# A change to a kernel

A Trainium2 kernel in raw Bass. Each change is traced through the code before it is run; then its result is given, and at the end why.

## The inputs

From the reference program:

~~~python
kernel_name = 'mk_adj_ffn_d1_adj_r2_4be098'
~~~

The reference program's inputs, by name, type and shape:

~~~text
x: float32 [8, 1024, 128]
adj: float32 [8, 1024, 1024]
L0_gnn_W_t: float32 [128, 128]
L0_gnn_b_t: float32 [128]
L0_gnn_W_h: float32 [128, 128]
L0_gnn_theta: float32 [128, 128]
L0_ffn_Wg: float32 [8, 128]
L0_ffn_bg: float32 [8]
L0_ffn_W1: float32 [8, 512, 128]
L0_ffn_b1: float32 [8, 512]
L0_ffn_W2: float32 [8, 128, 512]
L0_ffn_b2: float32 [8, 128]
~~~

## The kernel

This version passes the check below. Parts that the changes do not touch are left out, as marked.

~~~python
from contextlib import ExitStack
import concourse.bass as bass
from concourse import mybir
F32 = mybir.dt.float32
BF16 = mybir.dt.bfloat16
I32 = mybir.dt.int32
U32 = mybir.dt.uint32
ALU = mybir.AluOpType
ACT = mybir.ActivationFunctionType
AX_X = mybir.AxisListType.X
P = 128
EPS = 1e-5
DEG_EPS = 1e-6
def build(nc, x, x_t, adj_t, weights, b_gate, b_router, w1b_t, w2_t, b2, out):
    B, _, TD = x.shape
    D = P
    T = TD // D
    N = P * T
    NE = b_router.shape[1]
    H = w2_t.shape[1] // NE
    HC = H // P
    WB = H + HC
    K = 2
    TOK = B * N
    G = 2
# ... lines 26 to 29 left out
    GROWS = NE * REG
    SPARE = NE
# ... lines 32 to 34 left out
    ROW = D + 2
    GN = 3 * D
    R = 8
# ... lines 38 to 40 left out
    HALF = T // 2
    QT = 4
    routed = nc.dram_tensor("routed", (G * GROWS + SPARE * P, ROW), F32, kind="Internal").ap()
    expert_out = nc.dram_tensor("expert_out", (K * TOK + (G * NE + SPARE) * P, D), F32, kind="Internal").ap()
    expert_out_kb = expert_out[0:K * TOK, :].rearrange("(k b p t) d -> k b p (t d)", k=K, b=B, p=P)
    with ExitStack() as ctx:
        def sb(name, shape, dt=F32):
            return ctx.enter_context(nc.sbuf_tensor(name, shape, dt))
        def ps(name, shape):
            return ctx.enter_context(nc.psum_tensor(name, shape, F32))
        def sem(name):
            return ctx.enter_context(nc.semaphore(name))
        w_raw = sb("w_raw", [P, GN + NE])
        w_centred_sb = sb("w_centred_sb", [P, GN + NE])
        w_gnn_sb, wg_sb = w_centred_sb[:, 0:GN], w_centred_sb[:, GN:GN + NE]
        b_gate_sb = sb("b_gate_sb", [P, D])
        b_router_sb = sb("b_router_sb", [P, NE])
        w2_sb = sb("w2_sb", [P, NE * H])
        ident = sb("ident", [P, P])
        ones_f = sb("ones_f", [P, P])
# ... lines 61 to 67 stand in the diff
        f_hom = sb("f_hom", [P, T, D])
        het_gate = sb("het_gate", [P, 2, T, 2 * D])
        col_sum = sb("col_sum", [P, N])
# ... lines 71 to 82 stand in the diff
        top = sb("top", [P, T, 8])
        top_at = sb("top_at", [P, T, 8], U32)
        top_f = sb("top_f", [P, K, T])
        chosen = sb("chosen", [P, K, T, NE])
        picked = sb("picked", [P, T, NE], BF16)
        place = sb("place", [P, T, NE])
        place_k = sb("place_k", [P, K, T, NE])
# ... lines 90 to 102 left out
        b2_sb = in_adj(1, NE * D)
        y_in = in_adj(1, 2 * K * TD).rearrange("p (s k n) -> p s k n", s=2, k=K)
# ... lines 105 to 108 left out
        y_b = in_adj(0, 2 * D).rearrange("p (s n) -> p s n", s=2)
        y_out = in_adj(0, R * D).rearrange("p (s n) -> p s n", s=R)
# ... lines 111 to 129 left out
        proj_ps = bank[4:6]
        w_sum_ps = bank[7][:, 0:GN + NE]
        gate_ps = bank[6][:, 0:T * NE]
        deg_ps = bank[4][:, GN:GN + T]
        rank_ps, total_ps = bank[7][:, 0:T * NE], bank[7][:, 128:128 + NE]
        s_const = sem("s_const")
        s_wexp = sem("s_wexp")
        s_bias = sem("s_bias")
        x_loaded = [sem(f"x_loaded{i}") for i in range(2)]
        x_t_loaded = [sem(f"x_t_loaded{i}") for i in range(2)]
        adj_loaded = [[sem(f"adj_loaded{i}_{q}") for q in range(QT)] for i in range(2)]
        adj_used = sem("adj_used")
# ... lines 142 to 149 stand in the diff
        deg_summed, deg_read, norm_ready = sem("deg_summed"), sem("deg_read"), sem("norm_ready")
        projected, proj_read = sem("projected"), sem("proj_read")
        gate_biased, gate_ready = sem("gate_biased"), sem("gate_ready")
        hom_ready, hom_read = sem("hom_ready"), sem("hom_read")
        x1_ready = sem("x1_ready")
        z_ready, z_negated, exp_ready = sem("z_ready"), sem("z_negated"), sem("exp_ready")
        x2n_ready = sem("x2n_ready")
        gated, scores_ready, gaps_ready = sem("gated"), sem("scores_ready"), sem("gaps_ready")
        x1_kept = sem("x1_kept")
        picked_ready, ranked, ranks_read = sem("picked_ready"), sem("ranked"), sem("ranks_read")
        p_exp_ready = sem("p_exp_ready")
# ... lines 161 to 167 stand in the diff
        rt_loaded = [sem(f"rt_loaded{i}") for i in range(R)]
        w1_loaded = [sem(f"w1_loaded{i}") for i in range(R)]
        rt_turned, rt_t_ready = sem("rt_turned"), sem("rt_t_ready")
        h_ready = [sem("h_ready_act"), sem("h_ready_dve")]
        h_t_ready = [sem("h_t_ready_act"), sem("h_t_ready_dve")]
        y_ready, y_biased, y_scaled = sem("y_ready"), sem("y_biased"), sem("y_scaled")
        returned = [sem(f"returned{i}") for i in range(R)]
# ... lines 175 to 177 left out
        assert P == D, "a tile's table entry tab_e serves rows of w1b_t and columns of b2_sb"
# ... lines 179 to 195 left out
        def cols(at, n):
            return bass.ds(at, n)
        @block.sync
        def _(sp):
            def load_rows(b, par):
                sp.dma_start(x1[:, cols(b * TD, TD)], x[bass.ds(b, 1), :, :].rearrange("b p n -> (b p) n")
                             ).then_inc(x_loaded[par], 16)
            def load_turned(b, par):
                if not isinstance(b, int) or b >= 2:
                    sp.wait_ge(projected, T * (b - 1))
                sp.dma_start(x_t_sb[:, par, :], x_t[bass.ds(b, 1), :, :].rearrange("b p n -> (b p) n")
                             ).then_inc(x_t_loaded[par], 16)
            def load_adj(b, par):
                for q in range(QT):
                    if not isinstance(b, int) or b >= 2:
# ... lines 211 to 218 left out
            load_turned(0, 0)
            load_rows(1, 1)
            load_adj(1, 1)
            load_turned(1, 1)
            sp.dma_start(w2_sb[:, :], w2_t).then_inc(s_wexp, 16)
            sp.wait_ge(spares_ready, 1)
            for j in range(SPARE):
                sp.dma_start(routed[G * GROWS + j * P:G * GROWS + (j + 1) * P, :], pad_rows[:, j, :]
                             ).then_inc(spares_written, 16)
            with sp.Fori(1, B // 2) as r:
                for par in range(2):
                    load_rows(2 * r + par, par)
                    load_turned(2 * r + par, par)
                    load_adj(2 * r + par, par)
            def entries(tab, at, n, most):
                return nc.values_load_multi_w_load_instructions(
                    tab[0:1, cols(at, n)], engines=(mybir.EngineType.SP,), min_val=0, max_val=most,
                    skip_runtime_bounds_check_because="the table's entries lie in these bounds for any routing"
                )[1]
            def write_pads(g):
                sp.wait_ge(pads_ready, g + 1)
                sp.wait_ge(pad_at_ready, g + 1)
                ends = entries(pad_at[:, g, :], 0, NE, G * GROWS - P)
                for e in range(NE):
                    sp.dma_start(routed[bass.ds(ends[e], P), :], pad_rows[:, e, :]).then_inc(pads_written, 16)
            def load_turn(i):
                rows = entries(tab_row, R * i, R, G * GROWS + (SPARE - 1) * P)
                experts = entries(tab_e, R * i, R, (NE - 1) * P)
                for s in range(R):
                    if not isinstance(i, int) or i >= 1:
                        sp.wait_ge(y_scaled, R * (i - 1) + s + 1)
                    sp.dma_start(rt[:, s, :], routed[bass.ds(rows[s], P), :]).then_inc(rt_loaded[s], 16)
# ... lines 251 to 257 left out
            def load_y(b, par):
                if not isinstance(b, int) or b >= 2:
# ... lines 260 to 289 left out
            load_turn(TURNS - 1)
            for s in range(R):
                sp.wait_ge(returned[s], 16 * TURNS)
            for b in range(B0, B):
                load_y(b, b % 2)
        @block.gpsimd
        def _(pool):
# ... lines 297 to 303 stand in the diff
            pool.affine_select(out=before[:, :], in_=ones_bf[:, :], compare_op=ALU.is_gt, fill=0.0, base=0,
                               pattern=[[1, P]], channel_multiplier=-1)
            pool.iota(iota_e[:, :], pattern=[[1, NE]], base=0, channel_multiplier=0,
                      allow_small_or_imprecise_dtypes=True)
            pool.iota(next_row[:, 0:NE], pattern=[[REG, NE]], base=0, channel_multiplier=0,
                      allow_small_or_imprecise_dtypes=True)
            pool.iota(tile_iota[:, :], pattern=[[1, max(GT)]], base=0, channel_multiplier=0,
# ... lines 311 to 313 left out
            pool.memset(pad_rows[:, :, :], 0.0).then_inc(pool_chain, 1)
            pool.memset(upto[:, :, :], 0.0).then_inc(pool_chain, 1)
            pool.wait_ge(pool_chain, 4)
            for e in range(NE):
                pool.memset(upto[:, e, 0:e + 1], 1.0)
            pool.iota(pad_rows[:, :, D:D + 1].bitcast(I32), pattern=[[P, NE], [0, 1]], base=K * TOK + G * NE * P,
                      channel_multiplier=1).then_inc(spares_ready, 1)
            for par in range(2):
                last = pool.iota(payload[:, par, :, :, D:D + 1].bitcast(I32), pattern=[[TOK, K], [1, T], [0, 1]], base=(par - 2) * N,
                                 channel_multiplier=T)
# ... lines 324 to 351 stand in the diff
            def scatter(b, par, which, first=False):
                if first:
                    pool.wait_ge(slots_ready, b + 1)
                    held()
                for n in which:
                    k, t = n // T, n % T
                    pool.indirect_dma_start(
                        routed[:, :], bass.IndirectOffsetOnAxis(ap=slot[:, par, k, t:t + 1], axis=0),
                        payload[:, par, k, t, :], None).then_inc(scattered[par], 16)
            def pad_ids(g):
                if g == 0:
                    pool.wait_ge(spares_written, 16 * SPARE)
                else:
                    pool.wait_ge(pads_written, 16 * NE * g)
# ... lines 366 to 386 stand in the diff
            pad_ids(0)
            with pool.Fori(1, B // 2 - 1) as i:
# ... lines 389 to 395 stand in the diff
                held()
                pool.indirect_dma_start(
                    expert_out[:, :], bass.IndirectOffsetOnAxis(ap=dest[:, s:s + 1], axis=0),
                    y_out[:, s, :], None).then_inc(returned[s], 16)
            def late(n):
                b = B - 2 + n // (K * T)
                scatter(b, b % 2, range(n % (K * T), n % (K * T) + 1), first=(n % (K * T) == 0))
# ... lines 403 to 413 left out
        def _(pe):
            def turn_x1(b, par, to=turn_ps):
                for h in range(2):
                    pe.wait_ge(x1_ready, 2 * b + h + 1)
                    for j in range(HALF):
                        m = pe.transpose(to[h][:, j * P:(j + 1) * P], z_sb[:, par, h * HALF + j, :], ident[:, :])
# ... lines 420 to 437 left out
            def degree(b):
                pe.wait_ge(sum_parts, QT * (b + 1))
                for t in range(T):
                    m = pe.matmul(deg_ps[:, t:t + 1], col_sum[:, t * P:(t + 1) * P], ones_f[:, 0:1],
                                  start=True, stop=True)
                m.then_inc(deg_summed, 1)
            def project(b, par, r, tiles):
                if tiles[0] == 0:
                    pe.wait_ge(x_t_loaded[par], 16 * (r + 1))
                    pe.wait_ge(deg_read, b + 1)
                for t in tiles:
                    if not isinstance(b, int) or b * T + t >= 2:
                        pe.wait_ge(proj_read, T * b + t - 1)
                    pe.matmul(proj_ps[t % 2][:, 0:GN], x_t_sb[:, par, t * P:(t + 1) * P], w_gnn_sb,
                              start=True, stop=True).then_inc(projected, 1)
            def aggregate(b, par, h, blocks):
                for c in blocks:
                    if h == 0:
                        pe.wait_ge(proj_read, T * b + c + 1)
                    if c == 0 and (not isinstance(b, int) or b >= 1):
                        pe.wait_ge(hom_read, 2 * (b - 1) + h + 1)
                    for j in range(HALF):
                        at = (c * T + h * HALF + j) * P
                        m = pe.matmul(hom_ps[h][:, j * P:(j + 1) * P], adj_sb[:, par, at:at + P],
                                      f_hom[:, c, :], start=(c == 0 and j == 0), stop=(c == T - 1),
# ... lines 463 to 467 left out
                    if c == T - 1 and h == 1:
                        pe.wait_ge(adj_used, QT * (b + 1))
                        pe.sem_inc(hom_ready, 1)
            def step(b, par, r, prev=True, nxt=True):
                aggregate(b, par, 0, range(0, 4))
                if prev:
                    turn_x1(b - 1, 1 - par)
                aggregate(b, par, 0, range(4, T))
                if prev:
                    router(b - 1)
                aggregate(b, par, 1, range(0, 2))
                if nxt:
                    degree(b + 1)
                aggregate(b, par, 1, range(2, 4))
                if prev:
                    ranks(b - 1)
                for c in range(3, T):
                    if c > 3:
                        aggregate(b, par, 1, range(c, c + 1))
                    if nxt:
                        project(b + 1, 1 - par, r + par, range(c - 3, c - 2))
                if nxt:
# ... lines 490 to 496 left out
            step(0, 0, 0, prev=False)
# ... lines 498 to 502 left out
            step(B - 1, 1, B // 2 - 1, nxt=False)
            def tile_step(i, c):
                tau = R * i + c
                known = isinstance(tau, int)
                t = tau + 2
                if not known or t < TILES:
                    s = (c + 2) % R
                    pe.wait_ge(rt_loaded[s], 16 * (i + (c + 2) // R + 1))
                    pe.transpose(bank[4 + c % 2][:, 0:P], rt[:, s, 0:D], ident[:, :]).then_inc(rt_turned, 1)
                t = tau - 1
                if not known or t >= 0:
                    col = pe.value_load(tab_w2[0:1, cols(t, 1)], min_val=0, max_val=(NE - 1) * H)
# ... lines 515 to 518 left out
                    for j in range(HC):
                        m = pe.matmul(bank[6 + (c + 1) % 2][:, 0:D], h_t[:, (c + 1) % 2, j * P:(j + 1) * P],
                                      w2_sb[:, cols(col + j * D, D)], start=(j == 0), stop=(j == HC - 1))
# ... lines 522 to 549 left out
                    ranks(B - 1)
                if c == 7:
                    pe.wait_ge(slots_ready, B)
            run_tiles(pe, tile_step, -2, beside, (TURN1,), lambda i: pe.wait_ge(tables_ready, 2))
        @block.scalar
        def _(act):
            def turned_evac(b, ps=turn_ps):
                for h in range(2):
# ... lines 558 to 571 stand in the diff
                    if not isinstance(b, int) or b >= 2:
                        act.wait_ge(turned, 2 * (b - 1))
                        act.wait_ge(x1_kept, b - 1)
# ... lines 575 to 581 stand in the diff
                if not isinstance(b, int) or b >= 2:
# ... lines 583 to 589 stand in the diff
                act.activation(payload[:, par, 1, :, 0:D], payload[:, par, 0, :, 0:D], ACT.Copy
                               ).then_inc(copied, 1)
            def keep(b, par):
                act.activation(x1[:, cols(b * TD, TD)], z_sb[:, par, :, :].rearrange("p t d -> p (t d)"), ACT.Copy
                               ).then_inc(x1_kept, 1)
            def gate(b, par):
                act.wait_ge(gate_biased, b + 1)
                g = het_gate[:, par, :, D:2 * D]
                act.activation(g, g, ACT.Tanh, scale=0.5).then_inc(gate_ready, 1)
            def elu_exp(b, par, h):
                sl = slice(h * HALF, (h + 1) * HALF)
                act.wait_ge(z_ready, 2 * b + h + 1)
                act.activation(neg_sb[:, sl, :], z_sb[:, par, sl, :], ACT.Relu, scale=-1.0).then_inc(z_negated, 1)
                act.wait_ge(z_negated, 2 * b + h + 1)
                act.activation(neg_sb[:, sl, :], neg_sb[:, sl, :], ACT.Exp, scale=-1.0).then_inc(exp_ready, 1)
            def prob_exp(b):
# ... lines 606 to 622 stand in the diff
                if nxt:
# ... lines 624 to 629 stand in the diff
            step(2, 0, 1)
            with act.Fori(1, B // 2 - 1) as i:
                step(2 * i + 1, 1, i)
                step(2 * i + 2, 0, i + 1)
            step(B - 1, 1, B // 2 - 1, nxt=False)
            def tile_step(i, c):
                tau = R * i + c
                known = isinstance(tau, int)
                t = tau + 2
                if not known or t < TILES:
                    act.wait_ge(rt_turned, t + 1)
                    act.activation(rt_t[:, c % 2, :], bank[4 + c % 2][:, 0:P], ACT.Copy).then_inc(rt_t_ready, 1)
                t = tau - 1
                if not known or t >= 0:
                    act.wait_ge(y_biased, t + 1)
                    act.activation(y_out[:, (c - 1) % R, :], y_b[:, (c + 1) % 2, :], ACT.Copy,
                                   scale=rt[:, (c - 1) % R, D + 1:D + 2]).then_inc(y_scaled, 1)
                t = tau + 1
                if not known or 0 <= t < TILES:
                    act.wait_ge(h_ready[0], t + 1)
                    for j in range(HC // 2):
                        m = act.activation(h_t[:, (c + 1) % 2, j * P:(j + 1) * P],
                                           bank[2 * ((c + 1) % 2)][:, j * P:(j + 1) * P], ACT.Relu,
                                           bias=w1[:, (c + 1) % R, H + j:H + j + 1])
                    m.then_inc(h_t_ready[0], 1)
            def store(b):
                act.wait_ge(out_ready, b + 1)
                act.dma_start(out[bass.ds(b, 1), :, :].rearrange("b p n -> (b p) n"), x1[:, cols(b * TD, TD)]
# ... lines 658 to 665 left out
            def beside(c):
# ... lines 667 to 676 left out
                if c == 6:
                    keep(B - 1, 1)
# ... lines 679 to 682 left out
        @block.vector
        def _(dve):
            steps = [0]
            def fresh():
                dve.sem_clear(dve_chain)
                steps[0] = 0
            def link(ins):
# ... lines 690 to 703 stand in the diff
                else:
# ... lines 705 to 717 stand in the diff
                dve.wait_ge(adj_loaded[par][q], 16 * (r + 1))
                if q == 0:
                    if not isinstance(b, int) or b >= 1:
                        dve.wait_ge(deg_summed, b)
                    dve.tensor_tensor(col_sum[:, :], a[:, 0, :], a[:, 1, :], ALU.add).then_inc(sum_parts, 1)
                    return
                dve.wait_ge(sum_parts, QT * b + q)
                link(dve.tensor_tensor(col_sum[:, :], col_sum[:, :], a[:, 2 * q, :], ALU.add))
                dve.tensor_tensor(col_sum[:, :], col_sum[:, :], a[:, 2 * q + 1, :], ALU.add).then_inc(sum_parts, 1)
            def gate_bias(b, par):
                dve.wait_ge(proj_read, T * (b + 1))
                g = het_gate[:, par, :, D:2 * D]
                dve.tensor_tensor(g, g, b_gate_sb[:, :].rearrange("p (o d) -> p o d", o=1).broadcast_to((P, T, D)),
# ... lines 731 to 737 stand in the diff
                th = het_gate[:, par, sl, D:2 * D]
                z = z_sb[:, par, sl, :]
                fresh()
                dve.wait_ge(hom_read, 2 * b + h + 1)
                link(dve.tensor_tensor(z, z, het, ALU.subtract))
                dve.wait_ge(gate_ready, b + 1)
                link(dve.scalar_tensor_tensor(z, th, 1.0, z, ALU.add, ALU.mult))
                dve.scalar_tensor_tensor(z, z, 0.5, het, ALU.mult, ALU.add).then_inc(z_ready, 1)
            def residual(b, par, h):
                sl = slice(h * HALF, (h + 1) * HALF)
                z = z_sb[:, par, sl, :]
                zf = z.rearrange("p t d -> p (t d)")
                fresh()
                dve.wait_ge(exp_ready, 2 * b + h + 1)
                link(dve.scalar_tensor_tensor(z, z, 0.0, neg_sb[:, sl, :], ALU.max, ALU.add))
                dve.scalar_tensor_tensor(zf, zf, -1.0, x1[:, cols(b * TD + h * HALF * D, HALF * D)], ALU.add, ALU.add
                                         ).then_inc(x1_ready, 1)
# ... lines 755 to 763 stand in the diff
                                  ALU.add).then_inc(scores_ready, 1)
                dve.wait_ge(pool_const, 1)
                dve.wait_ge(scores_ready, b + 1)
                for t in range(T):
                    last = dve.max(top[:, t, :], scores[:, t, :])
                link(last)
                dve.tensor_tensor(p_exp[:, :], top[:, :, 1], top[:, :, 0], ALU.subtract).then_inc(gaps_ready, 1)
                for t in range(T):
                    last = dve.max_index(top_at[:, t, :], top[:, t, :], scores[:, t, :])
                link(last)
            def choose(b, par):
                link(dve.tensor_copy(top_f[:, :, :], top_at[:, :, 0:K].rearrange("p t k -> p k t")))
                iota4 = iota_e[:, :].rearrange("p (k t e) -> p k t e", k=1, t=1).broadcast_to((P, K, T, NE))
                top4 = top_f[:, :, :].rearrange("p k (t o) -> p k t o", o=1).broadcast_to((P, K, T, NE))
                link(dve.tensor_tensor(chosen[:, :, :, :], iota4, top4, ALU.is_equal))
                dve.tensor_tensor(picked[:, :, :], chosen[:, 0, :, :], chosen[:, 1, :, :], ALU.add
                                  ).then_inc(picked_ready, 1)
                if not isinstance(b, int) or b >= 2:
                    r = (b - par) // 2 if isinstance(b, int) else None
                    dve.wait_ge(scattered[par], 16 * K * T * (r if r is not None else route_r[0]))
                to = payload[:, par, :, :, D:D + 1].bitcast(I32)
                dve.tensor_scalar(to, to, float(2 * N), None, ALU.add)
                dve.wait_ge(p_exp_ready, b + 1)
                link(dve.tensor_scalar(p_sum[:, :], p_exp[:, :], 1.0, None, ALU.add))
                prob = [payload[:, par, k, :, D + 1] for k in range(K)]
                link(dve.reciprocal(prob[0], p_sum[:, :]))
                dve.tensor_tensor(prob[1], p_exp[:, :], prob[0], ALU.mult)
            def place_rows(b, par):
                fresh()
                dve.wait_ge(ranked, b + 1)
                now = next_row[:, cols(b * NE, NE)]
                nr = now.rearrange("p (o e) -> p o e", o=1).broadcast_to((P, T, NE))
                link(dve.tensor_tensor(place[:, :, :], rank_ps.rearrange("p (t e) -> p t e", t=T), nr, ALU.add))
                dve.tensor_tensor(next_row[:, cols((b + 1) * NE, NE)], now, total_ps, ALU.add)
                pl = place[:, :, :].rearrange("p (o t) e -> p o t e", o=1).broadcast_to((P, K, T, NE))
                link(dve.tensor_tensor(place_k[:, :, :, :], chosen[:, :, :, :], pl, ALU.mult))
                link(dve.tensor_reduce(slot_f[:, :, :], place_k[:, :, :, :], AX_X, ALU.add))
                dve.wait_ge(copied, b + 1)
                dve.tensor_scalar(slot[:, par, :, :], slot_f[:, :, :], group_at[:, cols(b, 1)], None, ALU.add
                                  ).then_inc(slots_ready, 1)
            route_r = [None]
            def tile_table(g, parts):
                first, end = [next_row[:, b * NE:(b + 1) * NE] for b in first_batch[g:g + 2]]
                at = group_at[:, first_batch[g]:first_batch[g] + 1]
                iota, reaches = tile_iota[:, 0:GT[g]], reach[:, 0:GT[g], :]
                wide = (P, GT[g], NE)
                mine = slice(first_tile[g], first_tile[g + 1])
                fresh()
                if 0 in parts:
                    dve.wait_ge(slots_ready, first_batch[g + 1])
                    dve.tensor_scalar(pad_at[:, g, :], end, at, None, ALU.add).then_inc(pad_at_ready, 1)
                    link(dve.tensor_tensor(tiles_e[:, :], end, first, ALU.subtract))
                    link(dve.tensor_scalar(count_i[:, :], tiles_e[:, :], float(P - 1), None, ALU.add))
                    link(dve.tensor_scalar(count_i[:, :], count_i[:, :], 7, None, ALU.logical_shift_right))
                    link(dve.tensor_copy(tiles_e[:, :], count_i[:, :]))
                if 1 in parts:
                    link(dve.tensor_tensor(tiles_upto[:, :, :], upto[:, :, :],
                                           tiles_e[:, :].rearrange("p (o f) -> p o f", o=1).broadcast_to((P, NE, NE)),
                                           ALU.mult))
                    link(dve.tensor_reduce(tiles_end[:, :], tiles_upto[:, :, :], AX_X, ALU.add))
                if 2 in parts:
                    link(dve.tensor_tensor(tiles_e[:, :], tiles_e[:, :], tiles_end[:, :], ALU.subtract))
                    link(dve.scalar_tensor_tensor(row_of[:, 0:NE], tiles_e[:, :], float(P), first, ALU.mult, ALU.add))
                    dve.tensor_scalar(row_of[:, NE:NE + 1], tiles_end[:, NE - 1:NE], -float(P), float(G * GROWS),
                                      ALU.mult, ALU.add)
                    link(dve.tensor_scalar(row_of[:, 0:NE], row_of[:, 0:NE], at, None, ALU.add))
                    link(dve.tensor_tensor(row_step[:, :], row_of[:, 1:NE + 1], row_of[:, 0:NE], ALU.subtract))
                if 3 in parts:
                    link(dve.tensor_tensor(reaches, iota.rearrange("p (t o) -> p t o", o=1).broadcast_to(wide),
                                           tiles_end[:, :].rearrange("p (o e) -> p o e", o=1).broadcast_to(wide),
                                           ALU.is_ge))
                if 4 in parts:
                    link(dve.tensor_reduce(tile_e[:, 0:GT[g]], reaches, AX_X, ALU.add))
                if 5 in parts:
                    link(dve.tensor_tensor(reaches, reaches,
                                           row_step[:, :].rearrange("p (o e) -> p o e", o=1).broadcast_to(wide),
                                           ALU.mult))
                if 6 in parts:
                    link(dve.tensor_reduce(tile_row[:, 0:GT[g]], reaches, AX_X, ALU.add))
                if 7 in parts:
                    link(dve.scalar_tensor_tensor(tile_row[:, 0:GT[g]], iota, float(P), tile_row[:, 0:GT[g]],
                                                  ALU.mult, ALU.add))
                    dve.tensor_scalar(tab_w2[:, mine], tile_e[:, 0:GT[g]], float(NE - 1), float(H), ALU.min, ALU.mult)
                    dve.tensor_scalar(tab_e[:, mine], tile_e[:, 0:GT[g]], float(NE - 1), float(P), ALU.min, ALU.mult)
                    dve.tensor_scalar(tab_row[:, mine], tile_row[:, 0:GT[g]], row_of[:, 0:1], None, ALU.add
                                      ).then_inc(tables_ready, 1)
            def sums(b, par, r, parts):
                if not isinstance(b, int) or b < B:
                    for q in parts:
# ... lines 853 to 864 stand in the diff
                if nxt:
                    degree(b + 1)
                if prev:
                    route_r[0] = r - 1 + par
                    choose(b - 1, 1 - par)
# ... lines 870 to 884 stand in the diff
            dve.wait_ge(s_const, 48)
# ... lines 886 to 895 stand in the diff
            step(2, 0, 1)
            with dve.Fori(1, B // 2 - 2) as i:
                step(2 * i + 1, 1, i)
                step(2 * i + 2, 0, i + 1)
            step(B - 3, 1, B // 2 - 2)
            step(B - 2, 0, B // 2 - 1, nxt2=False)
            step(B - 1, 1, B // 2 - 1, nxt=False, nxt2=False)
            def result_step(i, c):
                tau = R * i + c
                known = isinstance(tau, int)
                t = tau - 1
                if not known or t >= 0:
# ... lines 908 to 910 left out
                    dve.tensor_copy(dest[:, s:s + 1], rt[:, s, D:D + 1].bitcast(I32))
                    if known and t == 0:
                        dve.wait_ge(s_bias, 16)
                    col = dve.value_load(tab_e[0:1, cols(t, 1)], min_val=0, max_val=(NE - 1) * D)
# ... lines 915 to 917 left out
                    dve.tensor_tensor(y_b[:, (c + 1) % 2, :], bank[6 + (c + 1) % 2][:, 0:D],
                                      b2_sb[:, cols(col, D)], ALU.add).then_inc(y_biased, 1)
            def hidden_step(i, c):
                tau = R * i + c
                known = isinstance(tau, int)
                t = tau + 1
                if not known or 0 <= t < TILES:
                    dve.wait_ge(h_ready[1], t + 1)
                    for j in range(HC // 2):
                        n = HC // 2 + j
                        m = dve.tensor_scalar(h_t[:, (c + 1) % 2, n * P:(n + 1) * P],
                                              bank[1 + 2 * ((c + 1) % 2)][:, j * P:(j + 1) * P],
                                              w1[:, (c + 1) % R, H + n:H + n + 1], 0.0, ALU.add, ALU.max)
# ... lines 931 to 934 left out
            def add_rows(b, par, r, part, parts):
                n = TD // parts
                fresh()
                dve.wait_ge(y_loaded[par], 16 * K * (r + 1))
                at = slice(part * n, (part + 1) * n)
                xb = x1[:, cols(b * TD + part * n, n)]
                link(dve.tensor_tensor(y_in[:, par, 0, at], y_in[:, par, 0, at], y_in[:, par, 1, at], ALU.add))
                last = dve.tensor_tensor(xb, xb, y_in[:, par, 0, at], ALU.add)
                if part == parts - 1:
                    last.then_inc(out_ready, 1)
            def beside(c):
# ... lines 946 to 952 stand in the diff
                    route_r[0] = B // 2 - 1
                    choose(B - 1, 1)
                if c == 6:
                    place_rows(B - 1, 1)
            tile_step(-1, R - 1)
            for c in range(R + 1):
                tile_step(0, c)
                beside(c)
            for c in range(1, R + 1):
                tile_step(1, c)
                tile_table(1, range(c - 1, c))
# ... lines 964 to 978 left out
def kernel(x, adj, L0_gnn_W_t, L0_gnn_b_t, L0_gnn_W_h, L0_gnn_theta, L0_ffn_Wg, L0_ffn_bg, L0_ffn_W1, L0_ffn_b1,
# ... lines 980 to 987 left out
    rows = lambda a: c(np.broadcast_to(np.asarray(a).reshape(1, -1), (P, a.size)))
# ... lines 989 to 992 left out
    arrays = {
# ... lines 994 to 998 left out
        "b_gate": rows(np.asarray(L0_gnn_b_t)),
        "b_router": rows(np.asarray(L0_ffn_bg)),
        "w1b_t": c(np.concatenate([w1_t, b1_t], 2)).reshape(ne * d, h + h // P),
        "w2_t": c(w2_t).reshape(P, ne * h),
        "b2": rows(np.asarray(L0_ffn_b2)),
# ... lines 1004 to 1010 left out
~~~

## The check

Each version is built for the chip and then run in the instruction-level simulator with its race detector on. The run must end, and the outputs must be finite and agree with the reference within bounds. A version can fail by a data race, a semaphore race, a deadlock, NaN or inf, wrong values, a read of memory that it has not written, or a refusal by the build. The simulator fills memory that was never written with NaN and refuses most reads of bytes that still belong to an earlier tile.

## Change 1, to the kernel above

~~~diff
--- before.py
+++ after.py
@@ -61,7 +61,7 @@
         before = sb("before", [P, P], BF16)
         ones_bf = sb("ones_bf", [P, P], BF16)
         iota_e = sb("iota_e", [P, NE])
-        minus_half = sb("minus_half", [P, T])
+        minus_half = sb("minus_half", [P, 2, T])
         adj_sb = sb("adj_sb", [P, 2, T * N])
         x1 = sb("x1", [P, B * TD])
         x_t_sb = sb("x_t_sb", [P, 2, N])
@@ -71,12 +71,15 @@
         x1_t = sb("x1_t", [P, N])
         z_sb = sb("z_sb", [P, 2, T, D])
         neg_sb = sb("neg_sb", [P, T, D])
-        stats = sb("stats", [P, 2, T, 6])
-        mean_var = sb("mean_var", [P, 2, T, 2])
-        rstd = sb("rstd", [P, 2, T])
-        deg_sb = sb("deg_sb", [P, T])
-        norm = sb("norm", [P, 2, T])
-        rstd_norm = sb("rstd_norm", [P, T])
+        neg_mean = sb("neg_mean", [P, T])
+        squares = sb("squares", [P, T])
+        unused = sb("unused", [P, T, D])
+        deg_var = sb("deg_var", [P, 2, T])
+        norm_rstd = sb("norm_rstd", [P, 2, 2, T])
+        norm_x_rstd = sb("norm_x_rstd", [P, 2, T])
+        stats = sb("stats", [P, T, 6])
+        mean_var = sb("mean_var", [P, T, 2])
+        rstd = sb("rstd", [P, T])
         shift = sb("shift", [P, T])
         payload = sb("payload", [P, 2, K, T, ROW])
         scores = sb("scores", [P, T, NE])
@@ -142,8 +145,8 @@
         iotas = sem("iotas")
         pool_const = sem("pool_const")
         dve_const = sem("dve_const")
-        stats_ready = [sem(f"stats_ready{i}") for i in range(2)]
-        rstd_ready = [sem(f"rstd_ready{i}") for i in range(2)]
+        means_ready, squares_ready = sem("means_ready"), sem("squares_ready")
+        stats_ready, rstd_ready = sem("stats_ready"), sem("rstd_ready")
         w_summed, w_centred = sem("w_summed"), sem("w_centred")
         turned, x1_t_ready = sem("turned"), sem("x1_t_ready")
         sum_parts = sem("sum_parts")
@@ -161,7 +164,7 @@
         slots_ready, shift_ready, copied = sem("slots_ready"), sem("shift_ready"), sem("copied")
         scattered = [sem(f"scattered{i}") for i in range(2)]
         dve_chain, pool_chain = sem("dve_chain"), sem("pool_chain")
-        dve_waits, pool_waits = sem("dve_waits"), sem("pool_waits")
+        dve_waits, pool_waits, act_waits = sem("dve_waits"), sem("pool_waits"), sem("act_waits")
         spares_ready, spares_written = sem("spares_ready"), sem("spares_written")
         pads_ready, pads_written = sem("pads_ready"), sem("pads_written")
         pad_at_ready, tables_ready = sem("pad_at_ready"), sem("tables_ready")
@@ -297,7 +300,7 @@
             pool.memset(ident[:, :], 0.0).then_inc(pool_chain, 1)
             pool.memset(ones_bf[:, :], 1.0).then_inc(pool_chain, 1)
             pool.memset(ones_f[:, :], 1.0)
-            pool.memset(minus_half[:, :], -0.5)
+            pool.memset(minus_half[:, :, :], -0.5)
             pool.wait_ge(pool_chain, 2)
             pool.affine_select(out=ident[:, :], in_=ident[:, :], compare_op=ALU.not_equal, fill=1.0, base=0,
                                pattern=[[-1, P]], channel_multiplier=1)
@@ -324,28 +327,30 @@
             last.then_inc(pool_const, 1)
             def held():
                 pool.sem_inc(pool_waits, 1)
-            def rstd_of(ln, b):
+            def first_norm(b, par):
                 pool.sem_clear(pool_chain)
-                if ln == 0 and (not isinstance(b, int) or b >= 1):
-                    pool.wait_ge(proj_read, T * b)
-                pool.wait_ge(stats_ready[ln], b + 1)
+                pool.wait_ge(squares_ready, b + 1)
                 held()
-                pool.tensor_scalar(rstd[:, ln, :], mean_var[:, ln, :, 1], EPS, None, ALU.add).then_inc(pool_chain, 1)
+                pool.tensor_scalar(deg_var[:, 1, :], squares[:, :], 1.0 / D, EPS, ALU.mult, ALU.add
+                                   ).then_inc(pool_chain, 1)
                 pool.wait_ge(pool_chain, 1)
-                pool.tensor_tensor(rstd[:, ln, :], rstd[:, ln, :], minus_half[:, :], ALU.pow
-                                   ).then_inc(rstd_ready[ln], 1)
-            def degree_norm(b, par):
+                pool.wait_ge(deg_read, b + 1)
+                pool.tensor_tensor(norm_rstd[:, par, :, :], deg_var[:, :, :], minus_half[:, :, :], ALU.pow
+                                   ).then_inc(pool_chain, 1)
+                pool.wait_ge(pool_chain, 2)
+                pool.tensor_tensor(norm_x_rstd[:, par, :], norm_rstd[:, par, 0, :], norm_rstd[:, par, 1, :], ALU.mult
+                                   ).then_inc(norm_ready, 1)
+            def second_rstd(b):
                 pool.sem_clear(pool_chain)
-                pool.wait_ge(deg_read, b + 1)
-                pool.tensor_tensor(norm[:, par, :], deg_sb[:, :], minus_half[:, :], ALU.pow).then_inc(pool_chain, 1)
+                pool.wait_ge(stats_ready, b + 1)
+                held()
+                pool.tensor_scalar(rstd[:, :], mean_var[:, :, 1], EPS, None, ALU.add).then_inc(pool_chain, 1)
                 pool.wait_ge(pool_chain, 1)
-                if not isinstance(b, int) or b >= 1:
-                    pool.wait_ge(proj_read, T * b)
-                pool.tensor_tensor(rstd_norm[:, :], norm[:, par, :], rstd[:, 0, :], ALU.mult).then_inc(norm_ready, 1)
+                pool.tensor_tensor(rstd[:, :], rstd[:, :], minus_half[:, 0, :], ALU.pow).then_inc(rstd_ready, 1)
             def second_shift(b):
                 pool.sem_clear(pool_chain)
-                pool.wait_ge(rstd_ready[1], b + 1)
-                pool.tensor_tensor(shift[:, :], mean_var[:, 1, :, 0], rstd[:, 1, :], ALU.mult
+                pool.wait_ge(rstd_ready, b + 1)
+                pool.tensor_tensor(shift[:, :], mean_var[:, :, 0], rstd[:, :], ALU.mult
                                    ).then_inc(pool_chain, 1)
                 pool.wait_ge(pool_chain, 1)
                 pool.tensor_scalar(shift[:, :], shift[:, :], -1.0, None, ALU.mult).then_inc(shift_ready, 1)
@@ -366,21 +371,18 @@
                 pool.iota(pad_rows[:, :, D:D + 1].bitcast(I32), pattern=[[P, NE], [0, 1]],
                           base=K * TOK + g * NE * P, channel_multiplier=1).then_inc(pads_ready, 1)
             def step(b, par, prev=2, nxt=True):
-                if nxt:
-                    rstd_of(0, b + 1)
                 if prev > 1:
                     scatter(b - 2, par, range(0, 3), first=True)
                 if prev:
-                    rstd_of(1, b - 1)
+                    second_rstd(b - 1)
                     second_shift(b - 1)
                 if prev > 1:
                     scatter(b - 2, par, range(3, 7))
                 if nxt:
-                    degree_norm(b + 1, 1 - par)
+                    first_norm(b + 1, 1 - par)
                 if prev > 1:
                     scatter(b - 2, par, range(7, K * T))
-            rstd_of(0, 0)
-            degree_norm(0, 0)
+            first_norm(0, 0)
             step(0, 0, prev=0)
             step(1, 1, prev=1)
             step(2, 0)
@@ -389,7 +391,7 @@
                 step(2 * i + 1, 1)
                 step(2 * i + 2, 0)
             step(B - 1, 1, nxt=False)
-            rstd_of(1, B - 1)
+            second_rstd(B - 1)
             second_shift(B - 1)
             def send(t, s):
                 pool.wait_ge(y_scaled, t + 1)
@@ -558,14 +560,32 @@
                     act.wait_ge(turned, 2 * b + h + 1)
                     act.activation(x1_t[:, h * HALF * P:(h + 1) * HALF * P], ps[h][:, :], ACT.Copy
                                    ).then_inc(x1_t_ready, 1)
+            def row_means(b, par, r, tiles):
+                if tiles[0] == 0:
+                    act.wait_ge(x_loaded[par], 16 * (r + 1))
+                    if not isinstance(b, int) or b >= 1:
+                        act.wait_ge(norm_ready, b)
+                    act.sem_inc(act_waits, 1)
+                for t in tiles:
+                    m = act.activation(unused[:, t, :], x1[:, cols(b * TD + t * D, D)], ACT.Copy, scale=-1.0 / D,
+                                       accum_out=neg_mean[:, t:t + 1])
+                if tiles[-1] == T - 1:
+                    m.then_inc(means_ready, 1)
+            def row_squares(b):
+                act.wait_ge(means_ready, b + 1)
+                act.sem_inc(act_waits, 1)
+                for t in range(T):
+                    m = act.activation(unused[:, t, :], x1[:, cols(b * TD + t * D, D)], ACT.Square,
+                                       bias=neg_mean[:, t:t + 1], accum_out=squares[:, t:t + 1])
+                m.then_inc(squares_ready, 1)
             def project_evac(b, par, tiles):
                 if tiles[0] == 0:
                     act.wait_ge(norm_ready, b + 1)
                 for t in tiles:
                     act.wait_ge(projected, T * b + t + 1)
-                    act.activation(f_hom[:, t, :], proj_ps[t % 2][:, 0:D], ACT.Copy, scale=rstd_norm[:, t:t + 1])
+                    act.activation(f_hom[:, t, :], proj_ps[t % 2][:, 0:D], ACT.Copy, scale=norm_x_rstd[:, par, t:t + 1])
                     act.activation(het_gate[:, par, t, :], proj_ps[t % 2][:, D:GN], ACT.Copy,
-                                   scale=rstd[:, 0, t:t + 1]).then_inc(proj_read, 1)
+                                   scale=norm_rstd[:, par, 1, t:t + 1]).then_inc(proj_read, 1)
             def hom_evac(b, par, h):
                 act.wait_ge(hom_ready, 2 * b + h + 1)
                 if h == 0:
@@ -575,7 +595,7 @@
                 for j in range(HALF):
                     t = h * HALF + j
                     m = act.activation(z_sb[:, par, t, :], hom_ps[h][:, j * P:(j + 1) * P], ACT.Copy,
-                                       scale=norm[:, par, t:t + 1])
+                                       scale=norm_rstd[:, par, 0, t:t + 1])
                 m.then_inc(hom_read, 1)
             def second_norm(b, par, r):
                 act.wait_ge(shift_ready, b + 1)
@@ -583,7 +603,7 @@
                     act.wait_ge(scattered[par], 16 * K * T * r)
                 for t in range(T):
                     m = act.activation(payload[:, par, 0, t, 0:D], z_sb[:, par, t, :], ACT.Identity,
-                                       bias=shift[:, t:t + 1], scale=rstd[:, 1, t:t + 1])
+                                       bias=shift[:, t:t + 1], scale=rstd[:, t:t + 1])
                 m.then_inc(x2n_ready, 1)
             def copy_rows(b, par):
                 act.wait_ge(x2n_ready, b + 1)
@@ -606,17 +626,22 @@
                 act.wait_ge(gaps_ready, b + 1)
                 act.activation(p_exp[:, :], p_exp[:, :], ACT.Exp).then_inc(p_exp_ready, 1)
             def step(b, par, r, prev=True, nxt=True):
+                if nxt:
+                    row_means(b + 1, 1 - par, r + par, range(0, HALF))
                 if prev:
                     turned_evac(b - 1)
+                if nxt:
+                    row_means(b + 1, 1 - par, r + par, range(HALF, T))
                 gate(b, par)
                 hom_evac(b, par, 0)
+                if nxt:
+                    row_squares(b + 1)
                 if prev:
                     second_norm(b - 1, 1 - par, r - 1 + par)
                 elu_exp(b, par, 0)
                 if prev:
                     prob_exp(b - 1)
                     copy_rows(b - 1, 1 - par)
-                    keep(b - 1, 1 - par)
                 if nxt:
                     project_evac(b + 1, 1 - par, range(0, 4))
                 hom_evac(b, par, 1)
@@ -624,6 +649,10 @@
                     project_evac(b + 1, 1 - par, range(4, 7))
                     elu_exp(b, par, 1)
                     project_evac(b + 1, 1 - par, range(7, T))
+                if prev:
+                    keep(b - 1, 1 - par)
+            row_means(0, 0, 0, range(T))
+            row_squares(0)
             project_evac(0, 0, range(T))
             step(0, 0, 0, prev=False)
             step(1, 1, 0)
@@ -690,14 +719,9 @@
                 steps[0] += 1
                 ins.then_inc(dve_chain, 1)
                 dve.wait_ge(dve_chain, steps[0])
-            def row_stats(b, par, ln, tiles, r=None):
+            def row_stats(b, par, tiles):
                 fresh()
-                if ln == 0:
-                    if tiles[0] == 0:
-                        dve.wait_ge(x_loaded[par], 16 * (r + 1))
-                        if not isinstance(b, int) or b >= 1:
-                            dve.wait_ge(rstd_ready[0], b)
-                elif tiles[0] == 0:
+                if tiles[0] == 0:
                     dve.wait_ge(x1_ready, 2 * b + 1)
                     if not isinstance(b, int) or b >= 1:
                         dve.wait_ge(shift_ready, b)
@@ -705,13 +729,12 @@
                     dve.wait_ge(x1_ready, 2 * (b + 1))
                 dve.sem_inc(dve_waits, 1)
                 for t in tiles:
-                    rows = x1[:, cols(b * TD + t * D, D)] if ln == 0 else z_sb[:, par, t, :]
-                    last = dve.bn_stats(stats[:, ln, t, :], rows)
+                    last = dve.bn_stats(stats[:, t, :], z_sb[:, par, t, :])
                 link(last)
                 for t in tiles:
-                    last = dve.bn_aggr(mean_var[:, ln, t, :], stats[:, ln, t, :])
+                    last = dve.bn_aggr(mean_var[:, t, :], stats[:, t, :])
                 if tiles[-1] == T - 1:
-                    last.then_inc(stats_ready[ln], 1)
+                    last.then_inc(stats_ready, 1)
             def column_sums(b, par, r, q):
                 a = adj_sb[:, par, :].rearrange("p (c n) -> p c n", c=T)
                 fresh()
@@ -731,7 +754,9 @@
                                   ALU.add).then_inc(gate_biased, 1)
             def degree(b):
                 dve.wait_ge(deg_summed, b + 1)
-                dve.tensor_scalar(deg_sb[:, :], deg_ps, DEG_EPS, None, ALU.add).then_inc(deg_read, 1)
+                if not isinstance(b, int) or b >= 1:
+                    dve.wait_ge(norm_ready, b)
+                dve.tensor_scalar(deg_var[:, 0, :], deg_ps, DEG_EPS, None, ALU.add).then_inc(deg_read, 1)
             def combine(b, par, h):
                 sl = slice(h * HALF, (h + 1) * HALF)
                 het = het_gate[:, par, sl, 0:D]
@@ -755,9 +780,9 @@
             def top_two(b, par):
                 fresh()
                 dve.wait_ge(gated, b + 1)
-                dve.wait_ge(rstd_ready[1], b + 1)
+                dve.wait_ge(rstd_ready, b + 1)
                 link(dve.tensor_tensor(scores[:, :, :], gate_ps.rearrange("p (t e) -> p t e", t=T),
-                                       rstd[:, 1, :].rearrange("p (t o) -> p t o", o=1).broadcast_to((P, T, NE)),
+                                       rstd[:, :].rearrange("p (t o) -> p t o", o=1).broadcast_to((P, T, NE)),
                                        ALU.mult))
                 dve.tensor_tensor(scores[:, :, :], scores[:, :, :],
                                   b_router_sb[:, :].rearrange("p (o e) -> p o e", o=1).broadcast_to((P, T, NE)),
@@ -853,12 +878,10 @@
                         column_sums(b, par, r, q)
             def step(b, par, r, prev=True, nxt=True, nxt2=True):
                 if prev:
-                    row_stats(b - 1, 1 - par, 1, range(HALF, T))
+                    row_stats(b - 1, 1 - par, range(HALF, T))
                 gate_bias(b, par)
                 if nxt:
                     sums(b + 1, 1 - par, r + par, range(2, QT))
-                else:
-                    tile_table(0, range(0, 3))
                 combine(b, par, 0)
                 if prev:
                     top_two(b - 1, 1 - par)
@@ -870,15 +893,16 @@
                 residual(b, par, 0)
                 if prev:
                     place_rows(b - 1, 1 - par)
-                row_stats(b, par, 1, range(0, HALF))
-                if not nxt:
-                    tile_table(0, range(3, 8))
+                row_stats(b, par, range(0, HALF))
                 if nxt2:
-                    row_stats(b + 2, par, 0, range(0, T), r + 1)
                     sums(b + 2, par, r + 1, range(0, 1))
+                elif nxt:
+                    tile_table(0, range(0, 6))
                 combine(b, par, 1)
                 if nxt2:
                     sums(b + 2, par, r + 1, range(1, 2))
+                elif nxt:
+                    tile_table(0, range(6, 8))
                 if nxt:
                     residual(b, par, 1)
             dve.wait_ge(pool_const, 1)
@@ -886,10 +910,8 @@
             dve.wait_ge(w_summed, 1)
             dve.scalar_tensor_tensor(w_centred_sb[:, :], w_sum_ps, -1.0 / D, w_raw[:, :], ALU.mult, ALU.add
                                      ).then_inc(w_centred, 1)
-            row_stats(0, 0, 0, range(T), 0)
             sums(0, 0, 0, range(QT))
             degree(0)
-            row_stats(1, 1, 0, range(T), 0)
             sums(1, 1, 0, range(0, 2))
             step(0, 0, 0, prev=False)
             step(1, 1, 0)
@@ -946,7 +968,7 @@
                 if c == 0:
                     residual(B - 1, 1, 1)
                 if c == 1:
-                    row_stats(B - 1, 1, 1, range(HALF, T))
+                    row_stats(B - 1, 1, range(HALF, T))
                 if c == 3:
                     top_two(B - 1, 1)
                 if c == 4:
~~~

### Trace

1. The diff in order.
   - `minus_half` becomes [P,2,T].
   - New buffers are `neg_mean`, `squares`, `unused`, `deg_var`, `norm_rstd`, `norm_x_rstd`. `stats`, `mean_var` and `rstd` lose their leading index; `deg_sb`, `norm` and `rstd_norm` go.
   - Semaphores: `means_ready`, `squares_ready` and `act_waits` are new; `stats_ready` and `rstd_ready` become scalars.
   - GpSimd: `rstd_of(0)` and `degree_norm` merge into `first_norm`; `second_rstd` replaces `rstd_of(1)`.
   - ScalarE: `row_means` and `row_squares` are added, and `keep(b-1)` moves to the end of the step.
   - VectorE: first-norm `row_stats` is removed, `degree` gains a wait, and `tile_table(0)` moves from step B-1 to step B-2.

2. Arithmetic. `row_means` uses `scale=-1.0 / D` with `accum_out`, which gives minus the mean. `row_squares` sums (x + neg_mean)², and `first_norm` computes squares/D + EPS, then power -0.5. Row 0 of `deg_var` holds degree + DEG_EPS, so `norm_rstd[:, par, 0]` is the old `norm` and index 1 the old first rstd. `norm_x_rstd` is their product. `project_evac` takes the product for `f_hom` and index 1 for `het_gate`; `hom_evac` takes index 0. Values match the old ones up to rounding.

3. Legality. The GpSimd operands are all SBUF; PSUM `deg_ps` is still read by VectorE. Bias is a [P,1] operand, and Copy and Square are ordinary functions with an accumulator output. Shapes agree: [P,2,T] on all three operands of the pow. `second_rstd` uses `minus_half[:, 0, :]`, [P,T].

4. Are the ScalarE same-engine hazards closed? `row_squares(b)` reads `neg_mean` after `wait_ge(means_ready, b + 1)`, incremented by the last tile of the second half; the queue is strict FIFO. Both functions write `unused`: for b≥1, `row_means(b)` first waits `norm_ready >= b`, which means `first_norm(b-1)` ended, which itself waited `squares_ready >= b`. The same wait protects `neg_mean` and `squares` from overwriting. For b=1 the value is 1, for b=2 it is 2. Closed.

5. `deg_var`. `degree(b)` writes row 0 after `norm_ready >= b`, so the previous pow has finished. Row 1 is written and read by GpSimd alone, with the chain waits between. `pool_chain` rises to 1 and 2 and both are awaited before any later clear; `second_rstd` and `second_shift` each raise it once and await it.

6. `norm_rstd[par]` for batch b overwrites batch b-2. Its readers are the product in `first_norm(b-2)`, `project_evac(b-2)`, `hom_evac(b-2, 0)` and `hom_evac(b-2, 1)`. The last of these increments `hom_read`, which VectorE awaits in `combine(b-2, 1)`, before `degree(b)` raises `deg_read` to b+1. The pow waits for that value. The product buffer has two slots, and its write follows the pow. The dropped `proj_read` wait had served the single-slot buffers.

7. Who waits for x before VectorE reads `x1` in `residual(b)`? The removed `row_stats` did. Now ScalarE waits `x_loaded[par] >= 16 * (r + 1)` and later issues `elu_exp(b)`, whose `exp_ready` precedes `residual`. Trips: step(0,0,0) gives b=1, r=0, value 16; step(1,1,0) gives b=2, r=1, value 32; loop step(2i+1,1,i) gives b=2i+2, r=i+1; step(B-2) gives B-1, value 16·(B/2). Right counts.

8. The wait moved later, so could `load_rows(b+2)` add to `x_loaded[par]` before the wait for b is met? The load of batch m follows issue of `load_adj(m-1)`, whose slot reuse needs `aggregate(m-3)`. In PE step m-3, `router(m-4)` needs evacuated transposes; ScalarE `turned_evac(m-4)` stands after the first half of `row_means(m-2)`, which holds the wait. For m=3 there is no previous batch: `project(1, ...)` tile 0 needs `deg_read >= 2`, behind `combine(0, 0)`, behind `hom_evac(0, 0)`, behind `row_means(1)`; PE blocks c≥4 come after it, and the last quarter of `load_adj(2)` needs those. For m=2 the first loop load has no printed dependency on x(0)'s wait, but neither had it before the change: the old wait sat on VectorE with no printed edge to SP. Some neighbouring SP lines are left out. This relation is not worsened by the diff.

9. Deadlock. ScalarE step b starts with `row_means(b+1)` needing `norm_ready >= b+1`; `project_evac(b)` in step b-1 already waited for exactly that. GpSimd `first_norm(b+1)` in step b needs `squares_ready` b+2 (ScalarE step b, after `hom_evac(b,0)`) and `deg_read` b+2 (VectorE step b). That VectorE degree needs `top_two(b-1)`, hence `rstd_ready >= b`, which GpSimd gives earlier in the same step. The new `degree(b+1)` wait for `norm_ready` b+1 concerns the step before. `row_squares` stands after `hom_evac(b,0)`, which needs PE's aggregate of f_hom already written and, for b≥2, `turned` at 2(b-1) and `x1_kept` at b-1, both from earlier steps. No cycle appears.

10. `keep(b-1)` late. It reads `z_sb[1-par]` and writes `x1[b-1]`. The next writer of that z slot is `hom_evac(b+1)`, which waits `x1_kept >= b`; `keep(0..b-1)` have been issued by the end of step b. Step B-1 keeps B-2, and `beside` keeps B-1. `residual(b-1)` read `x1` before transposes of the same batch, which `turned_evac` awaited. The first statistics of that batch are also earlier on ScalarE, which has since waited for the `norm_ready` that follows them.

11. `tile_table(0)` in step B-2. `elif nxt` holds only where nxt2 is false and nxt true: step B-2, once. Part 0 waits `slots_ready >= first_batch[1]`; `place_rows(B-3)` just before brings B-2 issued. The old call stood before `place_rows(B-2)`, so the same B-2 sufficed. Parts 0 to 5 end in a link and parts 6, 7 follow `combine`; `fresh()` clears a chain whose increments were all awaited. Does a scratch buffer share live bytes? Its declarations are left out; the old call ran beside live adjacency data without any wait on it, so nothing printed points to sharing.

12. Second norm. `mean_var` is rewritten after `shift_ready >= b`, and `rstd` is rewritten after `stats_ready >= b+1`, which lies behind `residual(b,1)` and thus behind ScalarE's `second_norm(b-1)`. Unchanged order.

13. Space. The step ranges give T = 8, so `unused` adds 4 KiB per partition and the rest is small. The total depends on B and NE and on lines left out, so it cannot be formed.

14. Weighing. No printed line leads to a failure. The riskiest new access is the moved x_loaded wait with VectorE's read of `x1`, closed by `dve.wait_ge(exp_ready, 2 * b + h + 1)` and by the placement of `row_means` before `turned_evac`. Residual risks are space for `unused` and the early x_loaded[0] overlap. The version is expected to pass.

Verdict before the run: it passes the check (chance of passing: 80 in 100).

### Result

The version failed with a semaphore race.

~~~text
SemaphoreRace: SP (I-94) increments semaphore 103:x_loaded0 from 16 to 32 and is not ordered after Activation (I-4893)'s wait for it >= 16, which can be met by SP (I-52) (incremented it to 16) and also by this update: on hardware the wait may pass after either.
~~~

## Trying a fix

Step 8 found the m=2 gap and dismissed it. SP I-94 is `load_rows(2, 0)`, taking `x_loaded0` from 16 to 32; I-4893 is the new `row_means(0)` wait, I-52 batch 0's load. ScalarE progress before the SP's next load is one order that would do; `load_turned`'s `projected` wait already supplies it, through `proj_read`, for both parities.

~~~diff
--- before.py
+++ after.py
@@ -231,6 +231,6 @@
             with sp.Fori(1, B // 2) as r:
                 for par in range(2):
+                    load_turned(2 * r + par, par)
                     load_rows(2 * r + par, par)
-                    load_turned(2 * r + par, par)
                     load_adj(2 * r + par, par)
             def entries(tab, at, n, most):
~~~

For batch b the SP now passes `projected >= T * (b - 1)` before `load_rows`. The last projection of b-2 needs `proj_read` from `project_evac(b-2)`, behind `row_means(b-2)` on ScalarE, so the next increment follows the wait. That projection needs no row of batch b, so no cycle arises. Counts and space stay the same. What remains is a fault hidden so far, such as scratch of the earlier `tile_table(0)` sharing adjacency bytes. Chance of passing: 80 in 100.

The patched version passed the check.

The pass confirms that the reordered loop closes the reported race and that no second fault stopped this run; the patched version was not run on a chip. It cures the fault through a real chain from ScalarE back to SP. It gives up issuing a batch's rows before the projections of the batch two earlier are done. The forecast's risk about `tile_table(0)` scratch was a guess at left-out declarations, and the pass bears out no fault there.

## Why change 1 failed

An increment that can meet a wait in place of the ones it counted must be ordered after that wait or after the increments it counted. The message applies this rule. What protected the old VectorE wait is not visible in the printed lines.

A chip could be harmed: the Trainium skill's DMA page says two DMAs in flight on one semaphore can fill each other's count, so x(2)'s early engines could hide unlanded rows of x(0).

The trace in hindsight. Step 8 went wrong. It reached the exact pair, then closed with "not worsened by the diff". That assumed that the old wait on VectorE and the new wait on ScalarE stand in the same order relation to SP. The diff moves the wait to another engine and position, so its order had to be proved anew.

Step 7's values are right, but they prove only that x has been counted, not which DMA did the counting. Step 8's argument for m=3 leans on `load_adj` waits that are not printed. Step 14 is false where it says that no printed line leads to a failure and that `exp_ready` and the placement of `row_means` close the access to `x1`: they order the read after a wait that the wrong DMA can help to meet. It also listed "the early x_loaded[0] overlap" as a residual risk while forecasting a pass; an unordered increment on a known pair deserved first rank.

To carry over. When a change moves or adds a wait on a DMA semaphore, look for an order from that wait, or from the increments it counts, to the next DMA that increments the same semaphore, above all at the first reuse at the loop's entry. If neither order is there and that next increment can meet the wait in place of the counted ones, that is a finding, even if the old wait seemed to lack one too.
